# A change to a kernel

A Trainium2 kernel in raw Bass. Each change is traced through the code before it is run; then its result is given, and at the end why.

## The inputs

From the reference program:

~~~python
kernel_name = 'mk_lm_tower_d2_tok_ids768_r4_55d991'
~~~

The reference program's inputs, by name, type and shape:

~~~text
x: int32 [32, 128]
mask_BS_i1_0: int32 [32, 128]
L0_tok_tok_w: float32 [30522, 192]
L0_tok_pos_w: float32 [128, 192]
L0_tok_type_w: float32 [2, 192]
L0_tok_gamma: float32 [192]
L0_tok_beta: float32 [192]
L0_attn_Wq: float32 [192, 192]
L0_attn_Wk: float32 [192, 192]
L0_attn_Wv: float32 [192, 192]
L0_ffn_phi: float32 [64, 16, 192]
L0_ffn_ln_g: float32 [64, 192]
L0_ffn_ln_b: float32 [64, 192]
L0_ffn_w1: float32 [64, 192, 384]
L0_ffn_b1: float32 [64, 384]
L0_ffn_w2: float32 [64, 384, 192]
L0_ffn_b2: float32 [64, 192]
L1_attn_w_qkv: float32 [576, 192]
L1_attn_w_proj: float32 [192, 192]
L1_attn_b_proj: float32 [192]
L1_ffn_router_w: float32 [192, 8]
L1_ffn_w1: float32 [8, 192, 768]
L1_ffn_b1: float32 [8, 768]
L1_ffn_w2: float32 [8, 768, 192]
L1_ffn_b2: float32 [8, 192]
~~~

## The kernel

This version passes the check below. Parts that the changes do not touch are left out, as marked.

~~~python
from contextlib import ExitStack
import concourse.bass as bass
from concourse import mybir
import numpy as np
F32 = mybir.dt.float32
F32R = mybir.dt.float32r
I32 = mybir.dt.int32
ALU = mybir.AluOpType
ACT = mybir.ActivationFunctionType
AX_X = mybir.AxisListType.X
ds = bass.ds
P = 128
NB = 32
# ... lines 14 to 16 left out
NG = NB // GB
# ... lines 18 to 26 left out
CAP = P * NB // NE1
# ... lines 28 to 46 left out
def turn_blocks(pe, main, rest, rows, ident, turned):
    for j in range(GB):
        last = pe.transpose(main[:, j * P:(j + 1) * P], main_of(rows, j), ident[:])
    last.then_inc(turned, 1)
    for i in range(2):
        last = pe.transpose(rest[:, i * P:(i + 1) * P], rest_of(rows, i), ident[:])
# ... lines 53 to 63 left out
        last = pe.matmul(out, w, m, start=n == 0, stop=n == len(pairs) - 1, **kw)
    return last
def keep_busy(pe, T, out, n):
    for _ in range(n):
        pe.matmul(out, T["spare"][:, 0:P], T["spare"][:], start=True, stop=True)
# ... lines 69 to 101 left out
def tower_program(nc, ins, out):
    with ExitStack() as ctx:
        al = Alloc(nc, ctx)
        T = {}
        T["ident"] = al.sb("ident", [P, P])
        T["h"] = al.sb("h_all", [P, NB, D])
# ... lines 108 to 110 left out
        T["bank"] = ctx.enter_context(nc.psum_tensor("bank", [P, 8, 512], F32))
        T["xs"] = nc.dram_tensor("slot_sums", [NS, NB, 1 + D], F32, kind="Internal").ap()
        T["lg"] = nc.dram_tensor("slot_logits", [NB, P, NC, P], F32, kind="Internal").ap()
        T["nm_rows"] = nc.dram_tensor("token_neg_max_rows", [NB, P], F32, kind="Internal").ap()
        T["nm"] = al.sb("token_neg_max", [P, NB])
        T["ys"] = nc.dram_tensor("slot_outputs", [NS, NB, D], F32, kind="Internal").ap()
# ... lines 117 to 121 left out
        with ExitStack() as c1:
            small = ExpertLoads(Alloc(nc, c1), al, "e0", NE0, H0, T["xs"].rearrange("s b d -> (s b) d"),
                                ins["w1_0"], ins["b1_0"], ins["w2_0"], (ins["ln_g"], ins["ln_b"]))
            with ExitStack() as c2:
# ... lines 126 to 130 left out
                for n, shape in (("M", [P, 2, D]), ("Wv", [P, 2, D]),
                                 ("causal", [P, P]), ("pos0", [P, D]), ("dtype", [P, D]),
                                 ("maskf", [P, NB]), ("gamma", [P, D]), ("beta", [P, D]),
                                 ("phiT0", [P, NS]), ("phiT1", [P, NS])):
                    T[n] = a2.sb(n, shape)
                T["ids"] = a2.sb("ids", [P, NB], I32)
# ... lines 137 to 150 left out
class ExpertLoads:
# ... lines 152 to 230 left out
    def first_turn(self, pe, u, banks, ident):
        pe.wait_ge(self.normed, u + 1)
        past(pe, self.x_taken, 2 * u)
        turn_blocks(pe, banks[0], banks[1], self.rows[u], ident, self.turned)
# ... lines 235 to 260 left out
class CombineLoads:
    def __init__(self, sb_of, sem_of, T, ins):
        sb, sem = sb_of.sb, sem_of.sem
        self.T, self.ins = T, ins
# ... lines 265 to 269 left out
        self.rank, self.numbers = sb("rank", [P, NE1]), sb("token_numbers", [P, NB])
# ... lines 271 to 326 left out
def tower_phase(nc, ins, T, small):
    with ExitStack() as ctx:
        al = Alloc(nc, ctx)
        sb, sem = al.sb, lambda n: al.sem(f"tower_{n}")
        bank, ident, h, half = T["bank"], T["ident"], T["h"], T["half"]
        ids = T["ids"]
        maski, type0, type1 = sb("maski", [P, NB], I32), sb("type0", [P, D]), sb("type1", [P, D])
# ... lines 334 to 362 left out
        v_done, v_took = sem("v_product"), sem("v_took")
# ... lines 364 to 384 left out
        nm_rows = sb("token_max_rows", [NB, P])
# ... lines 386 to 407 left out
        with nc.Block() as block:
# ... lines 409 to 448 left out
            def _(pool):
# ... lines 450 to 482 left out
                pool.memset(ident[:], 0.0).then_inc(consts, 1)
                pool.memset(T["causal"][:], 0.0).then_inc(consts, 1)
                pool.wait_ge(consts, 4)
                pool.affine_select(out=ident[:], in_=ident[:], compare_op=ALU.not_equal, fill=1.0, base=0,
# ... lines 487 to 493 left out
            def _(dve):
# ... lines 495 to 550 left out
                def attn(a, s):
                    if s == 0:
                        dve.wait_ge(xT_hi_ready, a + 1)
                        past(dve, v_done, 2 * a)
# ... lines 555 to 676 left out
                dve.memset(zero[:, :, 1:2], float(NB * P)).then_inc(zeroed, 1)
# ... lines 678 to 684 left out
            def _(act):
# ... lines 686 to 705 left out
                def evict(e_before, e, a, x, s):
                    if s == 7 and e is not None:
                        past(act, v_done, 2 * e)
# ... lines 709 to 725 left out
                    if s == 4 and a is not None:
                        past(act, av_done, 2 * a)
                        take(v_done, 2 * a + 1, v[:, 0:2, :], pair(b4), v_took)
                    if s == 5 and a is not None:
                        take(v_done, 2 * a + 2, v[:, 2:4, :], pair(b7), v_took)
# ... lines 731 to 782 left out
                act.activation(nm_rows[:], b5[0:NB, 0:P], ACT.Copy).then_inc(nm_rows_ready, 1)
            @block.tensor
            def _(pe):
                idle_bank = bank[:, 2, :]
                pe.wait_ge(T["spare_set"], 1)
                keep_busy(pe, T, idle_bank, 14)
# ... lines 789 to 793 left out
                keep_busy(pe, T, idle_bank, 48)
                def turn_x(e, k):
# ... lines 796 to 802 left out
                    for j in range(GB):
                        last = pe.transpose(b5[:, j * P:(j + 1) * P], xn[:, j, k * P:(k + 1) * P], ident[:])
# ... lines 805 to 824 left out
                def values(a, k):
# ... lines 826 to 834 left out
                    last.then_inc(v_done, 1)
                def turn_probs(a):
                    pe.wait_ge(v_took, 2 * a + 2)
                    pe.wait_ge(exp_done, a + 1)
                    for j in range(GB):
                        last = pe.transpose(b7[:, j * P:(j + 1) * P], ex[:, j, :], ident[:])
# ... lines 841 to 848 left out
                def turn_x3(x, k):
# ... lines 850 to 855 left out
                    for j in range(GB if k == 0 else 2):
                        last = pe.transpose(b5[:, j * P:(j + 1) * P], (main_of, rest_of)[k](x3[x % 3], j, 1), ident[:])
                    last.then_inc(x3T_done, 1)
                def turn_max(f):
                    pe.wait_ge(run_max_ready, (f + 1) * (NC - 1))
                    pe.wait_ge(xT_took, 2 * min(f + 4, NG))
                    for j in range(GB):
                        js = slice(j * P, (j + 1) * P)
                        last = pe.transpose(b5[:, js], run_max[:, f % 2, js], ident[:])
# ... lines 865 to 878 left out
                def turn_weights(n):
                    pe.wait_ge(exped, n + 1)
                    past(pe, disp_ready, n)
                    for j in range(GB):
                        js = slice(j * P, (j + 1) * P)
                        last = pe.transpose(b1[:, js], ls[:, n % 2, js], ident[:])
# ... lines 885 to 892 left out
                def slot(t, s, e, a, x, n0, n1, n2, f):
                    if (a == 0 and s != 1) or (a == 1 and s in (0, 2, 4)):
                        keep_busy(pe, T, idle_bank, 6 if (s, a) in ((0, 0), (5, 0), (0, 1)) else 3)
# ... lines 896 to 921 left out
                    if t == LAST and s in (6, 7):
                        small.first_turn(pe, s - 6, (b4, b7), ident)
                    if t == LAST and s == 6:
                        keep_busy(pe, T, b5, 6)
                each_slot(slot)
                keep_busy(pe, T, bank[:, 6, :], 4)
                pe.wait_ge(nm_ready, NG)
                pe.transpose(b5[0:NB, 0:P], T["nm"][:], ident[:]).then_inc(nm_turned, 1)
                keep_busy(pe, T, bank[:, 6, :], 4)
        return al
def past(eng, sem, value, wait=None):
    if not isinstance(value, int) or value > 0:
        if wait:
            wait(eng, sem, value)
        else:
            eng.wait_ge(sem, value)
def expert_phase(nc, T, name, L, dst, b2, act_fn, sem_of, routed_to=None, then=None):
# ... lines 939 to 942 left out
    with ExitStack() as ctx:
        sb = lambda n, *a: Alloc(nc, ctx).sb(f"{name}_{n}", *a)
        sem = lambda n: sem_of.sem(f"{name}_{n}")
        bank, ident = T["bank"], T["ident"]
# ... lines 947 to 993 left out
        with nc.Block() as block:
# ... lines 995 to 1046 left out
            if routed:
                @block.gpsimd
                def _(pool):
                    def turn(i):
                        for u in range(2):
                            n = i * 2 + u
                            for j in range(4):
# ... lines 1054 to 1057 left out
                                pool.indirect_dma_start(
                                    out=routed_to,
                                    out_offset=bass.IndirectOffsetOnAxis(ap=numbers[u][:, j, :], axis=0),
                                    in_=ysum[u][:, j, :], in_offset=None, bounds_check=NB * P - 1,
# ... lines 1062 to 1064 left out
            def _(pe):
                def turn_rows(n, u):
# ... lines 1067 to 1071 left out
                    turn_blocks(pe, bank[:, 0, :], bank[:, 1, :], rows[u], ident, turned)
# ... lines 1073 to 1100 left out
                if routed:
                    idle_bank = bank[:, 7, :]
                    keep_busy(pe, T, idle_bank, 4)
                    turn_rows(0, 0)
                    keep_busy(pe, T, idle_bank, 4)
                    turn_rows(1, 1)
                each_pair(pe, turn)
                if not routed:
                    keep_busy(pe, T, hbank(0, 0), 8)
# ... lines 1110 to 1221 left out
                        if routed and (not isinstance(n, int) or n > 0):
                            gate(n - 1, 1 - u, i - 1 + u)
                        if then is not None and isinstance(n, int) and n == n_exp - 1:
                            then.vector(dve)
                        dve.wait_ge(b2_in[u], 16 * (i + 1))
                        past(dve, stored[u], (64 if routed else 16) * i)
                        y_out = ysum[u][:].rearrange("p (a c) d -> p a c d", a=2)
                        y_in = ybank(u).rearrange("p a (c d) -> p a c d", c=2)
                        if in_quarters(n):
                            dve.wait_ge(tags_in[u], 16 * (i + 1))
                            dve.tensor_copy(numbers[u][:], tags[u][:, :, 1:2])
                            for j in range(4):
                                dve.wait_ge(w2_done, 2 * n + j + 1)
                                dve.tensor_tensor(ysum[u][:, j, :], quarter(j), b2s[u][:], ALU.add
                                                  ).then_inc(y_added, 1)
                                dve.wait_ge(act_steps, 2 * n + j + 1)
                                dve.tensor_scalar(ysum[u][:, j, :], stage[u][:, j, :], tags[u][:, j, 0:1], None, ALU.mult
                                                  ).then_inc(gated, 1)
                            continue
                        for k in range(halves):
                            part = slice(k * (2 // halves), (k + 1) * (2 // halves))
                            dve.wait_ge(w2_done, halves * n + k + 1)
                            dve.tensor_tensor(y_out[:, part], y_in[:, part], b2s[u][:].unsqueeze(1).unsqueeze(1)
                                              .broadcast_to([P, 2 // halves, 2, D]), ALU.add).then_inc(y_added, 1)
                def gate(n, u, i):
                    dve.wait_ge(tags_in[u], 16 * (i + 1))
                    dve.tensor_copy(numbers[u][:], tags[u][:, :, 1:2])
                    for k in range(2):
                        js = slice(2 * k, 2 * k + 2)
                        dve.wait_ge(act_steps, 2 * n + k + 1)
                        dve.tensor_tensor(ysum[u][:, js, :], stage[u][:, js, :],
                                          tags[u][:, js, 0:1].broadcast_to([P, 2, D]), ALU.mult).then_inc(gated, 1)
                if routed:
                    split_x(0, 0)
                each_pair(dve, turn)
def combine_phase(nc, ins, T, out, early, large, sem_of):
    with ExitStack() as ctx:
        al = Alloc(nc, ctx)
        sb, sem = al.sb, sem_of.sem
        bank, ident, h, half = T["bank"], T["ident"], T["h"], T["half"]
        lg, nmb, cT, Whi, Wlo = early.lg, early.nmb, early.cT, early.Whi, early.Wlo
        cos, sin, rank, numbers = early.cos, early.sin, early.rank, early.numbers
        ysb = early.ysb
        cinv = sb("row_inv", [P, 1])
        st6, mv = sb("ln45_stats", [P, 2, 6]), sb("ln45_mean_var", [P, 2, 2])
        ve, rs = sb("ln45_var_eps", [P, 2]), sb("ln45_rstd", [P, 2])
        x4 = sb("x4", [P, D + DR])
        x4hi, x4lo, x4both = sb("x4T_hi", [P, 2 * P], F32R), sb("x4T_lo", [P, P], F32R), sb("x4T_hi_over_lo", [P, P], F32R)
        Wp = early.Wp
        straight, crossed = sb("rope_straight", [P, 2 * D]), sb("rope_crossed", [P, 2 * D])
        qk = sb("qk_padded", [P, 2 * NH, 2 * HD])
        vs = [sb(f"v_by_head{u}", [P, NH, 2 * HD]) for u in range(2)]
        kqT = sb("headsT_kq", [P, 2, 3 * P])
        nmx = sb("head_neg_max", [P, 4, 3])
        pr = sb("probs", [P, 4, 3, P])
        pT = sb("probsT1", [P, 4, 3, P])
        esum, einv = sb("head_exp_sum", [P, 4, 3]), sb("head_inv", [P, 4, 3])
        einv_wide, oT = sb("head_inv_wide", [P, 2, P]), sb("oT", [P, 2 * P])
        einvT = sb("head_invT", [P, 2 * P])
        x5 = [sb(f"x5_rows{k}", [P, 2, TAG + D]) for k in range(3)]
        x5T = sb("x5T", [P, 2, 2, P])
        rw0, rw1 = sb("router0", [P, P]), sb("router1", [P, P])
        upto, ones = sb("upto", [P, P]), sb("ones", [P, P])
        limit, so_far_wide = sb("expert_limit", [P, NE1]), sb("counted_so_far", [P, P])
        nlm, lx = sb("router_neg_max", [P, 2]), sb("router_less_max", [P, 2, NE1])
        lex, lsum = sb("router_exp", [P, 2, NE1]), sb("router_sum", [P, 2])
        ranked, first = sb("ranked", [P, 2, NE1]), sb("first", [P, 2])
        onehot_wide, over = sb("onehot", [P, P]), sb("over_limit", [P, 2, NE1])
        onehot, so_far = [w[:, 0:2 * NE1].rearrange("p (j e) -> p j e", e=NE1) for w in (onehot_wide, so_far_wide)]
        rows8, row_f = sb("row_by_expert", [P, 2, NE1]), sb("row_of_token", [P, 2])
        to_i = [sb(f"to_i{k}", [P, 2], I32) for k in range(3)]
        tables_in, router_in, lg_in = early.tables_in, early.router_in, early.lg_in
        ys_in = early.ys_in
        out_stored, steps = sem("out_stored"), sem("combine_vector_steps")
        scattered = [sem(f"scattered{k}") for k in range(3)]
        S = {n: sem(n) for n in (
            "values_padded", "padded", "pool_tables", "router_cleared", "Y_done",
            "h2_ready", "ln4_var", "ln4_rstd", "ln5_var", "ln5_rstd", "x4_ready", "x4T_done", "x4_hi_ready", "x4_split",
            "qk_done", "v_done", "v_took", "rope_ready", "qkT_done", "qk_took",
            "S_done", "head_max", "S_exp", "pT_done", "pT_took", "o_ready", "einv_ready", "head_out_done", "einvT_done", "einvT_took",
# ... lines 1302 to 1308 stand in the diff
        counts_out = bank[:, 7, 0:2 * NE1].rearrange("p (j e) -> p j e", e=NE1)
        NPAIR = NB // 2
        def each_turn(turn):
            def batch(b):
                return b if 0 <= b < NB else None
            def pair(first_turn, t):
                k, odd = divmod(t - first_turn, 2)
                return k if odd == 0 and 0 <= k < NPAIR else None
            for t in range(NB + 6):
                turn(t, t % 2, batch(t + 1), batch(t), batch(t - 1), batch(t - 2), batch(t - 3),
                     pair(5, t), pair(6, t), pair(7, t))
        def bank7_free(eng, a, r, z):
            eng.wait_ge(S["S_exp"], 4 * (NB if a is None else a + 1))
            past(eng, S["counts_read"], r if r is not None else z)
            past(eng, S["logits_read"], r if r is not None else z + 1)
        with nc.Block() as block:
            @block.sync
            def _(sp):
                def load_logits(b):
                    past(sp, S["C_exp"], b - 1)
                    early.load_logits(sp, b)
                def load_outputs(b):
                    past(sp, S["Y_done"], b - 1)
                    early.load_outputs(sp, b, slice(0, NC), ys_in)
                early.last_outputs(sp)
                def turn(t, u, n, y, q, a, p, r, z, w):
                    if 2 <= t + 1 < NB:
                        load_outputs(t + 1)
                    if t + 2 < NB:
                        load_logits(t + 2)
                    if t == NB - 4:
                        large.load_first_weights(sp)
                    if 0 <= t - 4 < NB:
                        sp.wait_ge(S["h3_ready"], t - 3)
                        sp.dma_start(out[(t - 4) * P:(t - 3) * P, :], h[:, t - 4, :]).then_inc(out_stored, 16)
                each_turn(turn)
                for k in range(3):
                    sp.wait_ge(scattered[k], 32 * ((NPAIR + 2 - k) // 3))
                large.load_rows(sp, 0, 0)
                sp.wait_ge(out_stored, 16 * NB)
            @block.gpsimd
            def _(pool):
                pool.memset(qk[:], 0.0).then_inc(S["padded"], 1)
                for u in range(2):
                    pool.memset(vs[u][:], 0.0).then_inc(S["values_padded"], 1)
                def rsqrt(k, n):
                    pool.wait_ge(S[f"ln{k + 4}_var"], n + 1)
                    pool.tensor_tensor(rs[:, k:k + 1], ve[:, k:k + 1], half[:, 0:1], ALU.pow
                                       ).then_inc(S[f"ln{k + 4}_rstd"], 1)
                def turn(t, u, n, y, q, a, p, r, z, w):
                    if w is not None:
                        pool.wait_ge(S["placed"], w + 1)
                        pool.wait_ge(S["numbered"], w + 1)
                        for j in range(2):
                            pool.indirect_dma_start(
                                out=T["xm"], out_offset=bass.IndirectOffsetOnAxis(ap=to_i[w % 3][:, j:j + 1], axis=0),
                                in_=x5[w % 3][:, j, :], in_offset=None, bounds_check=NE1 * CAP - 1,
                                oob_is_err=False).then_inc(scattered[w % 3], 16)
                    if y is not None:
                        rsqrt(0, y)
                    if p is not None:
                        rsqrt(1, p)
                    if t == 1:
                        pool.memset(upto[:], 1.0).then_inc(S["pool_tables"], 1)
                        pool.memset(ones[:], 1.0).then_inc(S["pool_tables"], 1)
                        pool.wait_ge(S["pool_tables"], 2)
                        pool.affine_select(out=upto[:], in_=upto[:], compare_op=ALU.is_ge, fill=0.0, base=0,
                                           pattern=[[1, P]], channel_multiplier=-1).then_inc(S["pool_tables"], 1)
                    if z is not None:
                        if z == 0:
                            pool.wait_ge(router_in, 64)
                        past(pool, scattered[z % 3], 32 * (z // 3))
                        pool.tensor_copy(x5[z % 3][:, :, 1:2], numbers[:, 2 * z:2 * z + 2].unsqueeze(2)
                                         ).then_inc(S["numbered"], 1)
                each_turn(turn)
            @block.tensor
            def _(pe):
                def heads_of(o, c, done):
                    matmuls(pe, o, [
                        (x4hi[:, 0:P], Whi[:, 0, c]), (x4hi[:, 0:P], Wlo[:, 0, c]), (x4lo[:], Whi[:, 0, c]),
                        (x4both[:], Whi[:, 1, c]), (x4both[:], Wlo[:, 1, c])]).then_inc(S[done], 1)
                def turn(t, u, n, y, q, a, p, r, z, w):
                    if t >= NB + 2:
                        keep_busy(pe, T, bank[:, 3, :], 6)
                    if y is not None:
                        if y == 0:
                            keep_busy(pe, T, bank[:, 6, :], 2)
                            pe.wait_ge(S["ones_set"], 2)
                        pe.wait_ge(ys_in[u], 16 * (y // 2 + 1))
                        pe.wait_ge(S["C_exp"], y + 1)
                        past(pe, S["h2_ready"], y)
                        past(pe, S["x4_split"], y)
                        for c in range(NC):
                            if y < 2 and c == NC - 1:
                                pe.wait_ge(early.ys_last_in[u], 16)
                            last = pe.matmul(bank[:, 0, 0:D + 1], cT[:, c, :], ysb[u][:, c, :],
                                             start=c == 0, stop=c == NC - 1)
                        last.then_inc(S["Y_done"], 1)
                    if q is not None:
                        if q == 0:
# ... lines 1409 to 1415 stand in the diff
                            pe.wait_ge(tables_in, 48)
                        pe.wait_ge(S["o_ready"], p + 1)
                        matmuls(pe, projected, [(oT[:, g * P:(g + 1) * P], Wp[:, g, :]) for g in range(2)]
                                ).then_inc(S["p_done"], 1)
                    if r is not None:
                        bank7_free(pe, a, r, z)
                        pe.wait_ge(S["x5_ready"], 2 * r + 2)
                        for j in range(2):
                            for k in range(2):
                                last = pe.transpose(bank[:, 7, (2 * j + k) * P:(2 * j + k + 1) * P],
                                                    x5[r % 3][:, j, TAG + k * DR:TAG + k * DR + P], ident[:])
                        last.then_inc(S["x5T_done"], 1)
                    if z is not None:
                        bank7_free(pe, a, r, z)
                        if z == 0:
                            pe.wait_ge(S["pool_tables"], 3)
                        pe.wait_ge(S["chosen"], z + 1)
                        matmuls(pe, bank[:, 7, 0:P], [(upto[:], onehot_wide[:]), (ones[:], so_far_wide[:])]
                                ).then_inc(S["counted"], 1)
                    if a is not None:
                        pe.wait_ge(S["S_exp"], 4 * a + 4)
                        for k in range(3):
                            for m in range(4):
                                s, g = divmod(k * 4 + m, 3)
                                last = pe.transpose(bank[:, 4 + k, m * P:(m + 1) * P], pr[:, s, g, :], ident[:])
                            last.then_inc(S["pT_done"], 1)
                    if q is not None:
                        pe.wait_ge(S["rope_ready"], q + 1)
                        past(pe, S["h3_ready"], q - 1)
                        for k in (1, 0):
                            for g in range(3):
                                last = pe.transpose(
                                    bank[:, 2 - k, g * P:(g + 1) * P],
                                    qk[:, k * NH + 4 * g:k * NH + 4 * g + 4, :].rearrange("p a d -> p (a d)"),
                                    ident[:])
                        last.then_inc(S["qkT_done"], 1)
                    if r is not None:
                        if r == 0:
                            pe.wait_ge(router_in, 64)
                        pe.wait_ge(S["x5T_took"], r + 1)
                        for j in range(2):
                            last = matmuls(pe, bank[:, 7, j * P:(j + 1) * P],
                                           [(x5T[:, j, 0, :], rw0[:]), (x5T[:, j, 1, :], rw1[:])])
                        last.then_inc(S["router_done"], 1)
                    if t < 2:
                        keep_busy(pe, T, bank[:, 6, :], 10)
                    if y is not None:
                        pe.wait_ge(S["x4_ready"], y + 1)
                        for k in range(2):
                            last = pe.transpose(x4T[:, k * P:(k + 1) * P], x4[:, k * P:(k + 1) * P], ident[:])
                        last.then_inc(S["x4T_done"], 1)
# ... lines 1467 to 1472 stand in the diff
                        if r is not None:
                            pe.wait_ge(S["logits_read"], r + 1)
                        if z is not None:
                            pe.wait_ge(S["counts_read"], z + 1)
                        for g in range(3):
                            gs = slice(g * P, (g + 1) * P)
                            for s in range(4):
                                rows = slice(32 * s, 32 * s + HD)
                                last = pe.matmul(bank[:, 4 + s, gs], kqT[rows, 1, gs], kqT[rows, 0, gs],
                                                 start=True, stop=True)
                                if g == 2:
# ... lines 1484 to 1498 stand in the diff
                                head = first + step * k
                                last = pe.matmul(bank[32 * k:32 * k + 32, 1, rows * P:(rows + 1) * P], vs[u][:, head, :],
                                                 pT[:, head % 4, head // 4, :], start=start, stop=stop)
                        last.then_inc(S["head_out_done"], 1)
                each_turn(turn)
                keep_busy(pe, T, bank[:, 3, :], 20)
            @block.scalar
            def _(act):
                def large_w1_hi(k):
                    act.wait_ge(large.w1_in[k], 48)
                    act.activation(large.w1hi[k][:], large.w1raw[k][:], ACT.Copy).then_inc(large.w1_hi_ready, 1)
                def exp_combine(b):
                    act.wait_ge(S["C_ready"], b + 1)
                    past(act, S["Y_done"], b)
                    act.activation(cT[:], lg[b % 2][:], ACT.Exp).then_inc(S["C_exp"], 1)
                def turn(t, u, n, y, q, a, p, r, z, w):
                    if a is not None:
                        for s in range(4):
                            act.wait_ge(S["head_max"], 2 * a + s // 2 + 1)
                            past(act, S["einv_ready"], a)
                            for g in range(3):
                                last = act.activation(pr[:, s, g, :], bank[:, 4 + s, g * P:(g + 1) * P], ACT.Exp,
                                                      bias=nmx[:, s, g:g + 1], accum_out=esum[:, s, g:g + 1])
                            last.then_inc(S["S_exp"], 1)
                    if r is not None:
                        act.wait_ge(S["x5T_done"], r + 1)
                        past(act, S["router_done"], r)
                        act.activation(x5T[:].rearrange("p j k t -> p (j k t)"), bank[:, 7, :], ACT.Copy
                                       ).then_inc(S["x5T_took"], 1)
                    if z is not None:
                        act.wait_ge(S["logits_read"], z + 1)
                        act.activation(lex[:], lx[:], ACT.Exp).then_inc(S["router_exped"], 1)
                    if t == NB:
                        large_w1_hi(0)
                    if a is not None:
                        for k in range(3):
                            act.wait_ge(S["pT_done"], 3 * a + k + 1)
                            past(act, S["head_out_done"], a)
                            act.activation(pT[:].rearrange("p s g n -> p (s g n)")[:, k * 512:(k + 1) * 512],
                                           bank[:, 4 + k, :], ACT.Copy).then_inc(S["pT_took"], 1)
                    if q is not None:
                        act.wait_ge(S["qkT_done"], q + 1)
                        past(act, S["S_done"], 4 * q)
                        act.activation(kqT[:], bank[:, 1:3, 0:3 * P], ACT.Copy).then_inc(S["qk_took"], 1)
                    if t == NB:
                        large_w1_hi(1)
                    if y is not None:
                        act.wait_ge(S["x4T_done"], y + 1)
                        past(act, S["v_done"], y)
                        act.activation(x4hi[:], x4T, ACT.Copy).then_inc(S["x4_hi_ready"], 1)
# ... lines 1549 to 1554 stand in the diff
                    if q is not None:
                        if q == 0:
                            act.wait_ge(S["values_padded"], 4)
                        act.wait_ge(S["v_done"], q + 1)
                        past(act, S["head_out_done"], q - 1)
                        by_halves = vs[1 - u][:].rearrange("p (i b) (e d) -> p i (b e) d", b=2, e=2)
                        act.activation(by_halves[:, :, 0:4:3, :],
                                       bank[:, 3, 0:D].rearrange("p (i b d) -> p i b d", b=2, d=HD), ACT.Copy).then_inc(S["v_took"], 1)
                act.wait_ge(S["router_cleared"], 1)
                act.dma_start(rw0[:, 0:NE1], ins["router"][0:P]).then_inc(router_in, 16)
                act.dma_start(rw1[DR:P, 0:NE1], ins["router"][P:D]).then_inc(router_in, 16)
                each_turn(turn)
                for k in range(3):
                    act.wait_ge(scattered[k], 32 * ((NPAIR + 2 - k) // 3))
                large.load_rows(act, 1, 1)
            @block.vector
            def _(dve):
                st = Steps(dve, steps)
                def less_max(b):
                    dve.wait_ge(lg_in[b % 2], 32 * (b // 2 + 1))
                    dve.tensor_tensor(lg[b % 2][:], lg[b % 2][:], nmb[b % 2][:].unsqueeze(1)
                                      .broadcast_to([P, NC, P]), ALU.add).then_inc(S["C_ready"], 1)
                def read_logits(r):
                    dve.wait_ge(S["router_done"], r + 1)
                    past(dve, S["router_exped"], r)
                    st.link(dve.tensor_reduce(nlm[:], router_out, AX_X, ALU.max, negate=True))
                    dve.tensor_tensor(lx[:], router_out, nlm[:].unsqueeze(2).broadcast_to([P, 2, NE1]), ALU.add
                                      ).then_inc(S["logits_read"], 1)
                def read_counts(z):
                    dve.wait_ge(S["counted"], z + 1)
                    st.did(dve.tensor_tensor(so_far[:, 0, :], so_far[:, 1, :], onehot[:, 1, :], ALU.add))
                    st.link(dve.tensor_tensor(over[:], counts_out, limit[:].unsqueeze(1).broadcast_to([P, 2, NE1]),
                                              ALU.is_ge))
                    dve.scalar_tensor_tensor(rows8[:], over[:], float(NE1 * CAP), counts_out, ALU.mult, ALU.add
                                             ).then_inc(S["counts_read"], 1)
                def large_w1_lo(k):
                    dve.wait_ge(large.w1_hi_ready, k + 1)
                    dve.tensor_tensor(large.w1lo[k][:], large.w1raw[k][:], large.w1hi[k][:].bitcast(F32),
                                      ALU.subtract).then_inc(large.w1_split, 1)
                def widen():
                    dve.tensor_copy(einv_wide[:, 0, :].rearrange("p (g s d) -> p g s d", g=2, s=4),
                                    einv[:, :, 0:2].rearrange("p s g -> p g s").unsqueeze(3)
                                    .broadcast_to([P, 2, 4, HD]))
                    dve.tensor_copy(einv_wide[:, 1, :].rearrange("p (s d) -> p s d", s=4),
                                    einv[:, :, 2:3].broadcast_to([P, 4, 2 * HD])).then_inc(S["einv_ready"], 1)
                def turn(t, u, n, y, q, a, p, r, z, w):
                    if t == 1:
                        dve.wait_ge(S["values_padded"], 2)
                        for k in range(2):
                            dve.memset(vs[k][:, 8, HD:HD + 1], 1.0).then_inc(S["values_padded"], 1)
                    if t == 3:
                        dve.wait_ge(router_in, 64)
                        dve.tensor_scalar(limit[:], rank[:], float(NE1 + 1), -float(CAP), ALU.subtract, ALU.mult)
                        st.wait()
                        st.did(dve.tensor_scalar(so_far[0:1, 0, :], rank[0:1, :], float(NE1), -float(CAP),
                                                 ALU.subtract, ALU.mult))
                        st.wait()
                    if a is not None:
                        past(dve, S["S_exp"], 4 * a)
                        for k in range(2):
                            dve.wait_ge(S["S_done"], 4 * a + 2 * k + 2)
                            dve.tensor_reduce(nmx[:, 2 * k:2 * k + 2, :], bank[:, 4 + 2 * k:6 + 2 * k, 0:3 * P]
                                              .rearrange("p s (g n) -> p s g n", g=3), AX_X, ALU.max,
                                              negate=True).then_inc(S["head_max"], 1)
                    if w is not None:
                        past(dve, scattered[w % 3], 32 * (w // 3))
                        dve.wait_ge(S["counts_read"], w + 1)
                        st.did(dve.tensor_tensor(rows8[:], rows8[:], onehot, ALU.mult))
                        dve.wait_ge(S["router_exped"], w + 1)
                        part = st.mark(dve.tensor_reduce(lsum[:], lex[:], AX_X, ALU.add))
                    if z is not None:
                        dve.wait_ge(S["logits_read"], z + 1)
                        choice = st.mark(dve.scalar_tensor_tensor(ranked[:], lx[:], 0.0, rank[:].unsqueeze(1)
                                                                  .broadcast_to([P, 2, NE1]), ALU.is_equal, ALU.mult))
                    if p is not None:
                        dve.wait_ge(S["head_out_done"], p + 1)
                        past(dve, S["p_done"], p)
                        dve.wait_ge(S["einvT_took"], p + 1)
                        dve.tensor_tensor(oT[:], head_out, einvT[:], ALU.mult).then_inc(S["o_ready"], 1)
                    if w is not None:
# ... lines 1635 to 1707 left out
                    if a is not None:
                        past(dve, S["einvT_done"], a)
# ... lines 1710 to 1714 left out
                    if t == NB + 1:
# ... lines 1716 to 1720 left out
                    if y is not None:
                        dve.wait_ge(S["x4_hi_ready"], y + 1)
                        past(dve, S["v_done"], y)
# ... lines 1724 to 1731 left out
                    if t == NB:
# ... lines 1733 to 1740 left out
def host_layout(inputs):
    a = {k: np.asarray(v) for k, v in inputs.items()}
    return {
# ... lines 1744 to 1751 left out
        "numbers": np.ascontiguousarray(np.arange(NB * P, dtype=np.float32).reshape(NB, P).T),
# ... lines 1753 to 1774 left out
def kernel(**inputs):
# ... lines 1776 to 1781 left out
    out = nc.dram_tensor("out", (NB, P, D), F32, kind="ExternalOutput").ap()
# ... lines 1783 to 1785 left out
~~~

## The check

Each version is built for the chip and then run in the instruction-level simulator with its race detector on. The run must end, and the outputs must be finite and agree with the reference within bounds. A version can fail by a data race, a semaphore race, a deadlock, NaN or inf, wrong values, a read of memory that it has not written, or a refusal by the build. The simulator fills memory that was never written with NaN and refuses most reads of bytes that still belong to an earlier tile.

## Change 1, to the kernel above

~~~diff
--- before.py
+++ after.py
@@ -1302,7 +1302,7 @@
             "p_done", "h3_ready", "x5_ready", "x5T_done", "x5T_took", "router_done", "logits_read",
             "router_exped", "chosen", "counted", "counts_read", "placed", "numbered")}
         S.update(ones_set=early.ones_set, W_split=early.W_split, C_ready=early.C_ready, C_exp=early.C_exp)
-        head_out, head_inv = bank[:, 1, 0:2 * P], bank[:, 2, 0:2 * P]
+        head_out, head_inv = bank[:, 1, 0:2 * P], bank[:, 3, 2 * P:4 * P]
         x4T = bank[:, 0, 2 * P:4 * P]
         projected = bank[:, 1, 0:D]
         router_out = bank[:, 7, 0:2 * P].rearrange("p (j e) -> p j e", e=P)[:, :, 0:NE1]
@@ -1409,7 +1409,6 @@
                             pe.wait_ge(S["W_split"], 1)
                         pe.wait_ge(S["x4_split"], q + 1)
                         past(pe, S["qk_took"], q)
-                        past(pe, S["einvT_took"], q - 1)
                         heads_of(bank[:, 2, 0:2 * D], slice(0, 2 * D), "qk_done")
                     if p is not None:
                         if p == 0:
@@ -1467,6 +1466,13 @@
                     if q is not None:
                         past(pe, S["v_took"], q)
                         heads_of(bank[:, 3, 0:D], slice(2 * D, 3 * D), "v_done")
+                    if a is not None:
+                        past(pe, S["v_took"], min(a + 1, NB))
+                        pe.wait_ge(S["einv_ready"], a + 1)
+                        for g in range(2):
+                            last = pe.transpose(bank[:, 3, (2 + g) * P:(3 + g) * P], einv_wide[:, g, :], ident[:])
+                        last.then_inc(S["einvT_done"], 1)
+                    if q is not None:
                         pe.wait_ge(S["qk_took"], q + 1)
                         if a is not None:
                             pe.wait_ge(S["pT_took"], 3 * a + 3)
@@ -1484,15 +1490,11 @@
                                     last.then_inc(S["S_done"], 1)
                     if a is not None:
                         past(pe, S["qk_took"], min(t, NB))
-                        pe.wait_ge(S["einv_ready"], a + 1)
-                        for g in range(2):
-                            last = pe.transpose(bank[:, 2, g * P:(g + 1) * P], einv_wide[:, g, :], ident[:])
-                        last.then_inc(S["einvT_done"], 1)
                         pe.wait_ge(S["pT_took"], 3 * a + 3)
                         pe.wait_ge(S["v_took"], a + 1)
                         past(pe, S["h3_ready"], t - 2)
                         if t > NB:
-                            keep_busy(pe, T, bank[:, 3, :], 4)
+                            keep_busy(pe, T, bank[:, 0, :], 4)
                         for first, step, rows, start, stop in ((0, 2, 0, True, False), (1, 2, 0, False, True),
                                                                (8, 1, 1, True, True)):
                             for k in range(4):
@@ -1549,6 +1551,7 @@
                     if n is not None:
                         exp_combine(n)
                     if a is not None:
+                        past(act, S["v_done"], min(a + 2, NB))
                         act.wait_ge(S["einvT_done"], a + 1)
                         past(act, S["o_ready"], a)
                         act.activation(einvT[:], head_inv, ACT.Copy).then_inc(S["einvT_took"], 1)
~~~

### Trace

1. The hunks in order.
- `head_inv` moves from `bank[:, 2, 0:2 * P]` to `bank[:, 3, 2 * P:4 * P]`.
- PE drops the `einvT_took >= q - 1` wait before the qk product in bank 2.
- PE moves the two `einv_wide` transposes to just after the v product, with target bank 3 and waits on `v_took` and `einv_ready`.
- The old transposes are removed, and the `t > NB` `keep_busy` moves from bank 3 to bank 0.
- ACT gains a `v_done >= min(a + 2, NB)` wait before the `einvT` copy.

2. Shapes. `x4` is D+DR wide and is turned as two P blocks, and x5 reads `k * DR` plus P, so D = 192 and DR = 64. The v product takes columns 0:192 of bank 3 and the inverse takes 256:512. The columns are disjoint and stay within one 2 KiB bank. Each v product opens its own group and each transpose stands alone, so cleared written bits lose no sum.

3. Indices are y = t, q = t-1, a = t-2, p = t-3. Does the bank 3 transpose collide with ACT reading v?
- t = 2: a = 0, q = 1. PE waits `v_took >= 1`, issues v(1), waits `v_took >= 1` and `einv_ready >= 1`, and transposes. ACT waits `v_done >= 2` and `einvT_done >= 1`, copies, and only then reads v(1). The copy starts after both PE writes.
- t = 3: PE waits `v_took >= 2` before v(2). ACT makes that increment after its `einvT` copy. The Trainium skill's PSUM page calls the ScalarE queue strict FIFO, and this kernel already lets the last of three activations signal for all. This closes the steady state.
- t = 33 (NB+1): q is None and a = 31. PE waits `v_took >= 32`, already given by ACT in turn 32, and ACT waits `v_done >= 32`. Both can be met.

4. Does the earlier `einv_ready` wait close a cycle? In the printed DVE order the a section, which waits `einvT_done >= a`, stands before the y split. DVE needs S_exp(a) and the Y, qk and p products of this turn, and PE has issued their sources before the new place. S(q), now behind the wait, serves `head_max` only in the next turn. ACT reaches the copy after x4T and `exp_combine(n)`, whose Y_done(n) is also earlier on PE. Lines 1635 to 1714 are partly left out; the printed lines show no cycle.

5. Does bank 2 lose a needed wait? Its inverse tenant is gone. The qk product still waits `qk_took >= q`, and the qk turn waits `rope_ready`. The dropped wait has nothing left to guard there.

6. Is `keep_busy` in bank 0 safe at t = 33? The last tenant is batch 31, in turn 31. PE in turn 32 waits `x4_split >= 32`, which follows the hi copy, and PE already waited `x4_ready >= 32` after the Y use. No later y exists, so bank 0 is idle.

7. Other writers of bank 3: the head of the PE turn has `if t >= NB + 2: keep_busy(pe, T, bank[:, 3, :], 6)`, untouched, writing all 512 columns. Is the final ACT read of `head_inv` finished by then? Turn 33 transposes inverse 31 into bank 3 and brings `einvT_done` to 32. ACT then copies it, making `einvT_took` 32. PE goes on with these waits:
- `qk_took >= 32`, given in turn 32.
- `pT_took >= 96`, given by ACT before the einvT copy.
- `v_took >= 32`, given in turn 32.
- `h3_ready >= 31`, which covers batch 30, whose `oT` needs only `einvT_took >= 31`.

Then come `keep_busy` in bank 0, the head outputs, and turn 34, which opens with the bank 3 writes.

8. Can another chain cover it? `o_ready >= 32` would imply `einvT_took >= 32`, but PE waits for it in the p section after `keep_busy`. The r waits of turn 33 precede the transposes. So no printed wait between the transposes and the six matmuls implies the ACT copy is over. Formerly bank 3 held only v here, retired by `v_took >= 32`; the inverse sat in bank 2.

9. Effect: PE writes over columns 256:512 of bank 3 while ACT may still read them. The PSUM page says a TensorE write and a ScalarE read of one bank and quadrant at once is a collision. Twelve head matmuls and four fillers may leave time for the copy in practice, but time is not an order.

10. Weighing: steady turns, bank 2, bank 0 and the liveness tests close. The tail leaves an unordered pair in bank 3, PE in turn 34 against the ACT `einvT` copy of turn 33. The forecast is a data race; a detector blind to well-spaced accesses would let the version pass.

Verdict before the run: it fails with a data race (chance of passing: 14 in 100).

### Result

The version failed with a data race.

~~~text
PsumBankConflict: PSUM bank conflict (core 0): PE WRITE(bank) and the earlier Activation READ(bank) both use PSUM bank 3, partitions 0-31, and nothing orders them: the earlier instruction is Activation instruction #1963 and engine PE is only synchronized with Activation instructions through #1962.
Prior Instruction I-11280 : ACT Activation wait:S[o_ready]>=31 out=[dt.float32@head_invT_set:[[256, 128], [1, 256]]] in=[dt.float32@bank_set+1792:[[4096, 128], [1, 256]], 0, 1, 0] func=ActivationFunctionType.Copy  update:S[einvT_took]++1
Current Instruction I-9702 :  PE Matmult out=[dt.float32@bank_set+1536:[[4096, 128], [1, 512]]] in=[dt.float32r@spare_operand_set:[[512, 128], [1, 512]], dt.float32r@spare_operand_set:[[512, 128], [1, 128]]] start_tensor_calc=True stop_tensor_calc=True tile_size=(128, 128) tile_position=(0, 0) 
~~~

## Trying a fix

Step 7 found it: PE's I-9702 is the first `keep_busy(pe, T, bank[:, 3, :], 6)` of turn 34, Activation's #1963 (I-11280) the inverse 31 copy; PE knows only #1962. The fillers need an idle bank; bank 0 is one, whereas a wait would stall them.

~~~diff
--- before.py
+++ after.py
@@ -1390,5 +1390,5 @@
                 def turn(t, u, n, y, q, a, p, r, z, w):
                     if t >= NB + 2:
-                        keep_busy(pe, T, bank[:, 3, :], 6)
+                        keep_busy(pe, T, bank[:, 0, :], 6)
                     if y is not None:
                         if y == 0:
~~~

Bank 0 has had no user since batch 31 was split, and PE waited `x4_split` >= 32 in turn 32. The closing twenty fillers stay in bank 3: turn 34 first waits `o_ready` >= 32, which DVE gives only after `einvT_took` >= 32. No wait or count changes, so no deadlock is added. The remaining risk is a later fault hidden by the stop, in the last turns or the next phase; it looks small. Chance of passing: 90 in 100.

The patched version passed the check.

The run reports no other unordered access. Of the fillers that the patch moves, only those of turn 34 were unordered: the later ones follow turn 34's wait for `o_ready` >= 32. The patched version was not run on a chip. The patch cures the fault and gives up neither an overlap nor a part of the change. "Bank 0 has had no user since batch 31 was split" is false: turn 33 puts four PE fillers there. That no reader remains rests partly on left-out DVE lines. A wait for `einvT_took` 32 before the fillers would also order them.

## Why change 1 failed

The deciding rule is in the Trainium skill's PSUM page: a TensorE write and a ScalarE read of one bank and quadrant must be ordered, whichever columns they touch. An overlap on a chip raises PSUM_COLLISION and can corrupt the inverse.

Before the change, v was the only data read from bank 3, and its last read was retired by `v_took` before the drain turns. The inverse sat in bank 2, which those fillers never wrote.

The trace in hindsight. The forecast was right. Steps 7 and 8 decided it, and both hold: the first followed the waits of turn 33 into the untouched fillers of turn 34, the second showed that `o_ready` 32 is waited for too late.

The result settles step 9's doubt for the checker: the matmuls in between give no order. Step 4 rested partly on left-out DVE lines; the patched version keeps the early `einv_ready` wait and passes, so no deadlock came from there.

To carry over. When a PSUM tenant moves to another bank, list every writer of the new bank, filler matmuls in the drain turns included. Check, the last batch included, that each later write follows a wait which implies, directly or through other waits, that the new tenant's last read is over.
